# Trip schedule of the chunked x loads for the y table and of the ahead-of-time node chunks in the edge loop

A Trainium2 kernel in Tile, reviewed for correctness before it was run.

## The reference

~~~python
import numpy as np
import jax
import jax.numpy as jnp
def _softmax(x, axis=-1):
    return jax.nn.softmax(x, axis=axis)
def _gelu(x):
    return jax.nn.gelu(x, approximate=True)
def _silu(x):
    return jax.nn.silu(x)
def _sigmoid(x):
    return jax.nn.sigmoid(x)
def _layernorm(x, axis=-1, eps=1e-05):
    m = jnp.mean(x, axis=axis, keepdims=True)
    v = jnp.var(x, axis=axis, keepdims=True)
    return (x - m) / jnp.sqrt(v + eps)
def _scatter_add(tgt, idx, src, axis=0):
    return tgt.at[idx].add(src)
def _segment_sum(src, seg, n):
    return jax.ops.segment_sum(src, seg, n)
kernel_name = 'mk_gnn_resnorm_d1_gnn_r8_2c994b'
def setup_inputs(seed: int=0):
    np.random.seed(seed)
    _w = jnp.asarray
    def _rec_inputs():
        import jax
        import jax.numpy as jnp
        _gk = jax.random.key(seed)
        x = -0.0005121 + 1.001 * jax.random.normal(jax.random.fold_in(_gk, 1), (6250, 64), jnp.float32)
        _s = jax.random.randint(jax.random.fold_in(_gk, 2), (100000,), 0, 6250, jnp.int32)
        _d = jax.random.randint(jax.random.fold_in(_gk, 3), (100000,), 0, 6250, jnp.int32)
        _loop = jnp.arange(6250, dtype=jnp.int32)
        src = jnp.concatenate([_s, _d, _loop])
        dst = jnp.concatenate([_d, _s, _loop])
        _o = jnp.argsort(dst, stable=True)
        src = src[_o]
        dst = dst[_o]
        edge_attr_64 = 0.000189758 + 1.00013 * jax.random.normal(jax.random.fold_in(_gk, 12), (206250, 64), jnp.float32)
        return (x, src, dst, edge_attr_64)
    x, src, dst, edge_attr_64 = _rec_inputs()
    def _L0_gnn_setup():
        import jax, jax.numpy as jnp
        import numpy as np
        N_NODES = 6250
        N_EDGES = 100000
        IN_NODE = 64
        IN_EDGE = 64
        HIDDEN = 128
        OUT_NODE = 64
        def _linear_params(key, fan_in, fan_out):
            k1, k2 = jax.random.split(key)
            bound = 1.0 / np.sqrt(fan_in)
            W = jax.random.uniform(k1, (fan_out, fan_in), jnp.float32, -bound, bound)
            b = jax.random.uniform(k2, (fan_out,), jnp.float32, -bound, bound)
            return (W, b)
        key = jax.random.key(seed)
        ks = jax.random.split(key, 10)
        src_node_features = jax.random.normal(ks[0], (N_NODES, IN_NODE), jnp.float32)
        edge_index = jax.random.randint(ks[1], (2, N_EDGES), 0, N_NODES, dtype=jnp.int32).astype(jnp.int64)
        edge_attr = jax.random.normal(ks[2], (N_EDGES, IN_EDGE), jnp.float32)
        u = jax.random.normal(ks[3], (1, 16), jnp.float32)
        batch = jnp.zeros((N_NODES,), jnp.int64)
        W1a, b1a = _linear_params(ks[4], IN_NODE + IN_EDGE, HIDDEN)
        W1b, b1b = _linear_params(ks[5], HIDDEN, OUT_NODE)
        W2a, b2a = _linear_params(ks[6], IN_NODE + OUT_NODE, HIDDEN)
        W2b, b2b = _linear_params(ks[7], HIDDEN, OUT_NODE)
        Wr, br = _linear_params(ks[8], OUT_NODE + IN_NODE, OUT_NODE)
        return {'src_node_features': src_node_features, 'edge_index': edge_index, 'edge_attr': edge_attr, 'u': u, 'batch': batch, 'W1a': W1a, 'b1a': b1a, 'W1b': W1b, 'b1b': b1b, 'W2a': W2a, 'b2a': b2a, 'W2b': W2b, 'b2b': b2b, 'Wr': Wr, 'br': br}
    _L0_gnn_all = _L0_gnn_setup()
    _L0_gnn_in = {k: v for k, v in _L0_gnn_all.items() if k in ('u', 'W1a', 'b1a', 'W1b', 'b1b', 'W2a', 'b2a', 'W2b', 'b2b', 'Wr', 'br')}
    del _L0_gnn_all
    return {'x': x, 'src': src, 'dst': dst, 'edge_attr_64': edge_attr_64, 'L0_gnn_u': _L0_gnn_in['u'], 'L0_gnn_W1a': _L0_gnn_in['W1a'], 'L0_gnn_b1a': _L0_gnn_in['b1a'], 'L0_gnn_W1b': _L0_gnn_in['W1b'], 'L0_gnn_b1b': _L0_gnn_in['b1b'], 'L0_gnn_W2a': _L0_gnn_in['W2a'], 'L0_gnn_b2a': _L0_gnn_in['b2a'], 'L0_gnn_W2b': _L0_gnn_in['W2b'], 'L0_gnn_b2b': _L0_gnn_in['b2b'], 'L0_gnn_Wr': _L0_gnn_in['Wr'], 'L0_gnn_br': _L0_gnn_in['br']}
def reference(x, src, dst, edge_attr_64, L0_gnn_u, L0_gnn_W1a, L0_gnn_b1a, L0_gnn_W1b, L0_gnn_b1b, L0_gnn_W2a, L0_gnn_b2a, L0_gnn_W2b, L0_gnn_b2b, L0_gnn_Wr, L0_gnn_br):
    import jax
    import jax.numpy as jnp
    def _L0_gnn_ref(src_node_features, edge_index, edge_attr, u, batch, W1a, b1a, W1b, b1b, W2a, b2a, W2b, b2b, Wr, br):
        import jax, jax.numpy as jnp
        import numpy as np
        N_NODES = 6250
        N_EDGES = 100000
        IN_NODE = 64
        IN_EDGE = 64
        HIDDEN = 128
        OUT_NODE = 64
        def _linear_params(key, fan_in, fan_out):
            k1, k2 = jax.random.split(key)
            bound = 1.0 / np.sqrt(fan_in)
            W = jax.random.uniform(k1, (fan_out, fan_in), jnp.float32, -bound, bound)
            b = jax.random.uniform(k2, (fan_out,), jnp.float32, -bound, bound)
            return (W, b)
        n_nodes = src_node_features.shape[0]
        row, col = (edge_index[0], edge_index[1])
        msg = jnp.concatenate([src_node_features[col], edge_attr], axis=1)
        h = jax.nn.relu(msg @ W1a.T + b1a)
        h = h @ W1b.T + b1b
        sums = jax.ops.segment_sum(h, row, num_segments=n_nodes)
        counts = jax.ops.segment_sum(jnp.ones((h.shape[0],), h.dtype), row, num_segments=n_nodes)
        agg = sums / jnp.maximum(counts, 1.0)[:, None]
        z = jnp.concatenate([src_node_features, agg], axis=1)
        z = jax.nn.relu(z @ W2a.T + b2a)
        z = z @ W2b.T + b2b
        out = jnp.concatenate([z, src_node_features], axis=1) @ Wr.T + br
        return out
    edge_index = jnp.stack([src, dst])
    batch0 = jnp.zeros((6250,), jnp.int32)
    x = _layernorm(x + _L0_gnn_ref(x, edge_index, edge_attr_64, L0_gnn_u, batch0, L0_gnn_W1a, L0_gnn_b1a, L0_gnn_W1b, L0_gnn_b1b, L0_gnn_W2a, L0_gnn_b2a, L0_gnn_W2b, L0_gnn_b2b, L0_gnn_Wr, L0_gnn_br), axis=-1)
    return x
_drawn_inputs = setup_inputs
def setup_inputs(seed=0):
    import zlib
    import numpy as np
    out = dict(_drawn_inputs(seed))
    spreads = {}
    factors = {'edge_attr_64': 8.0,
     'L0_gnn_W1a': 8.0,
     'L0_gnn_b1a': 30.821,
     'L0_gnn_W1b': 8.0,
     'L0_gnn_b1b': 58.172,
     'L0_gnn_b2a': 28.271,
     'L0_gnn_b2b': 11.011,
     'L0_gnn_br': 4.291}
    for name, (base, spread) in spreads.items():
        noise = np.random.default_rng([zlib.crc32(name.encode()), seed]).standard_normal(out[name].shape)
        drawn = base * np.exp(spread * noise) if base else spread * noise
        out[name] = jnp.asarray(drawn.astype(out[name].dtype))
    for name, factor in factors.items():
        out[name] = (out[name] * factor).astype(out[name].dtype)
    return out
~~~

## The kernel before

This version deadlocked:

~~~text
DeadlockException: Deadlock detected!
Tile oh_510 (needed by I-511, InstMemset from kernel.py::731) is waiting for a slot of tag 'oh' (without tag= or offset=, a tile's tag is its name) of pool 'oh' (bufs=3); all of that tag's slots are held by oh_359, oh_362, oh_507.
If the tiles on a line above must be live at the same time, raise bufs= for their tag or give some of them another tag.
  line 1749, in kernel: with tile.TileContext(nc) as tc:
~~~

Parts that the change does not touch are left out, as marked.

~~~python
import math
from contextlib import ExitStack
import concourse.bass as bass
import concourse.tile as tile
from concourse import mybir
from concourse._compat import with_exitstack
from concourse.masks import make_identity
F32 = mybir.dt.float32
F32R = mybir.dt.float32r
BF16 = mybir.dt.bfloat16
I32 = mybir.dt.int32
U16 = mybir.dt.uint16
AF = mybir.ActivationFunctionType
ALU = mybir.AluOpType
PSUM = bass.MemoryType.PSUM
DRAM = bass.MemoryType.DRAM
P = 128
EPS = 1e-5
GRP = 52
SUB = 4
RUNS = 4
RED = 8
# ... lines 23 to 41 left out
):
    nc = tc.nc
    N, D = x.shape
    H = w1aT.shape[1]
    E = src.shape[0]
    NT = E // P
    NB = N // P + 1
    assert E % P == 0 and N % P != 0 and 2 * D == P and H == P
    NS = -(-(NT + NB) // (RUNS * RED)) * RUNS * RED
    RUN = NS // RUNS
    NPAD = NS - NT
    W = D + 2
    const = ctx.enter_context(tc.tile_pool(name="const", bufs=1))
    dram = ctx.enter_context(tc.tile_pool(name="dram", bufs=1, space=DRAM))
    rows = dram.tile([P * NS, W], F32, name="rows")
    sums = dram.tile([P * NS, D + 1], F32, name="sums")
    by_edge = ctx.enter_context(ExitStack())
    ep = by_edge.enter_context(tc.tile_pool(name="edge", bufs=1))
    src_i = ep.tile([P, NT], I32, name="src_i")
    nc.sync.dma_start(src_i, src.rearrange("(p t) -> p t", p=P))
    dst_i = ep.tile([P, NT], I32, name="dst_i")
    nc.scalar.dma_start(dst_i, dst.rearrange("(p t) -> p t", p=P))
    ident = const.tile([P, P], F32, name="ident")
    make_identity(nc, ident)
    iota_i = const.tile([P, P], I32, name="iota_i")
    nc.gpsimd.iota(iota_i, pattern=[[1, P]], base=0, channel_multiplier=0)
    iota = const.tile([P, P], F32, name="iota")
    nc.vector.tensor_copy(iota, iota_i)
    diff_i = const.tile([P, P], I32, name="diff_i")
    nc.gpsimd.iota(diff_i, pattern=[[1, P]], base=0, channel_multiplier=-1)
    before = const.tile([P, P], F32, name="before")
    nc.vector.tensor_scalar(before, diff_i, 0.0, None, op0=ALU.is_gt)
    ones = const.tile([P, P], F32, name="ones")
    nc.vector.memset(ones, 1.0)
    part_i = const.tile([P, 1], I32, name="part_i")
    nc.gpsimd.iota(part_i, pattern=[[0, 1]], base=0, channel_multiplier=NS)
    q = ep.tile([P, NPAD], F32, name="q")
    nc.gpsimd.iota(q, pattern=[[P, NPAD]], base=0, channel_multiplier=1, allow_small_or_imprecise_dtypes=True)
    t_f = ep.tile([P, NS], F32, name="t_f")
    nc.gpsimd.iota(t_f, pattern=[[1, NS]], base=0, channel_multiplier=0, allow_small_or_imprecise_dtypes=True)
    padrow = const.tile([P, W], F32, name="padrow")
    nc.vector.memset(padrow, 0.0)
    nc.vector.memset(padrow[:, D + 1 : D + 2], -1.0)
    eps = const.tile([P, 1], F32, name="eps")
    nc.vector.memset(eps, EPS)
    def load(ap, name):
        t = const.tile(list(ap.shape), F32, name=name)
        nc.scalar.dma_start(t, ap)
        return t
    def column(ap, name):
        t = const.tile([ap.shape[0], 1], F32, name=name)
        nc.scalar.dma_start(t, ap.rearrange("(p o) -> p o", o=1))
        return t
    def row(ap, name):
        t = const.tile([P, ap.shape[0]], F32, name=name)
# ... lines 97 to 106 left out
    mp = by_edge.enter_context(tc.tile_pool(name="msg", bufs=ahead + 1))
    edge_v = edge.rearrange("(p t) f -> p t f", p=P)
    msgs = {}
    def loads(g):
        msg = mp.tile([P, GRP, 2 * D], F32, name="msg")
# ... lines 112 to 123 left out
    hi = ep.tile([P, NT], BF16, name="hi")
    aux = ep.tile([P, NT, 2], F32, name="aux")
    rowidx = ep.tile([P, NT], I32, name="rowidx")
    padidx = ep.tile([P, NPAD], I32, name="padidx")
    keep = const.tile([P, NS], F32, name="keep")
    lastidx = const.tile([P, NB], I32, name="lastidx")
    cross = const.tile([P, RUNS - 1, NB], F32, name="cross")
    running = [const.tile([P, NB], F32, name=f"running{i}") for i in range(2)]
    def to_rows(idx, slot_i, n, pool):
        a = pool.tile([P, n], I32, name="slot_lo")
        nc.vector.tensor_scalar(a, slot_i, P - 1, None, op0=ALU.bitwise_and)
        b = pool.tile([P, n], I32, name="slot_hi")
        nc.vector.tensor_scalar(b, slot_i, 7, None, op0=ALU.arith_shift_right)
        nc.vector.scalar_tensor_tensor(idx, a, float(NS), b, op0=ALU.mult, op1=ALU.add)
    with tc.tile_pool(name="sort", bufs=1) as sp, tc.tile_pool(name="sort_ps", bufs=1, space=PSUM) as spp:
        tmp_i = sp.tile([P, NT], I32, name="tmp_i")
        nc.vector.tensor_scalar(tmp_i, src_i, 7, None, op0=ALU.arith_shift_right)
        nc.vector.tensor_copy(hi, tmp_i)
        lo_i = sp.tile([P, NT], I32, name="lo_i")
# ... lines 143 to 145 left out
        cnt = sp.tile([P, NB], F32, name="cnt")
        mask0 = sp.tile([P, NT], BF16, name="mask0")
# ... lines 148 to 151 left out
        ps = spp.tile([P, 2, NB], F32, name="cnt_ps")
        nc.tensor.matmul(ps[:, 0, :], before, cnt, start=True, stop=True)
        nc.tensor.matmul(ps[:, 1, :], ones, cnt, start=True, stop=True)
        total = sp.tile([P, NB], F32, name="total")
        nc.vector.tensor_copy(total, ps[:, 1, :])
        tiles_i = sp.tile([P, NB], I32, name="tiles_i")
        nc.vector.tensor_scalar(tiles_i, total, 1.0, float(P - 1), op0=ALU.max, op1=ALU.add)
        tiles_s = sp.tile([P, NB], I32, name="tiles_s")
        nc.vector.tensor_scalar(tiles_s, tiles_i, 7, None, op0=ALU.arith_shift_right)
        tiles = sp.tile([P, NB], F32, name="tiles")
        nc.vector.tensor_copy(tiles, tiles_s)
        ends = sp.tile([P, NB], F32, name="ends")
        nc.vector.tensor_tensor_scan(ends, ones[:, :NB], tiles, 0.0, op0=ALU.mult, op1=ALU.add)
        starts = sp.tile([P, NB], F32, name="starts")
# ... lines 166 to 168 left out
        last = sp.tile([P, NB], F32, name="last")
        nc.vector.tensor_scalar(last, ends, -1.0, None, op0=ALU.add)
        part_f = sp.tile([P, 1], F32, name="part_f")
        nc.vector.tensor_copy(part_f, part_i)
        nc.vector.tensor_scalar(lastidx, last, part_f, None, op0=ALU.add)
        pads = sp.tile([P, NB], F32, name="pads")
        nc.vector.scalar_tensor_tensor(pads, tiles, float(P), total, op0=ALU.mult, op1=ALU.subtract)
        padend = sp.tile([P, NB], F32, name="padend")
        nc.vector.tensor_tensor_scan(padend, ones[:, :NB], pads, 0.0, op0=ALU.mult, op1=ALU.add)
        padstart = sp.tile([P, NB], F32, name="padstart")
        nc.vector.tensor_sub(padstart, padend, pads)
        pslot = sp.tile([P, NPAD], F32, name="pslot")
        nc.vector.tensor_copy(pslot, q)
        pedge = sp.tile([P, NPAD], F32, name="pedge")
# ... lines 183 to 187 left out
        pslot_i = sp.tile([P, NPAD], I32, name="pslot_i")
# ... lines 189 to 202 left out
    CH = min(8, ngrp)
    with (
        tc.tile_pool(name="slot", bufs=2) as slp,
        tc.tile_pool(name="slot1", bufs=1) as slp1,
        tc.tile_pool(name="orow", bufs=2) as op,
        tc.tile_pool(name="ew", bufs=3) as ew,
        tc.tile_pool(name="eps", bufs=2, space=PSUM) as eps_p,
    ):
        one16 = slp1.tile([P, CH * GRP], U16, name="one16")
        nc.vector.memset(one16, 1)
        state = {"i": 0}
        def slots(c0, c1):
# ... lines 215 to 217 left out
            slot = slp1.tile([P, n], F32, name="slot", padded_shape=[P, CH * GRP])
            for b in range(NB):
                mask = slp.tile([P, n], U16, name="mask", padded_shape=[P, CH * GRP])
                nc.vector.tensor_scalar(mask, hi[:, c0:c1], float(b), None, op0=ALU.is_equal)
                scan = slp.tile([P, n], F32, name="scan", padded_shape=[P, CH * GRP])
# ... lines 223 to 231 left out
            slot_i = slp1.tile([P, n], I32, name="slot_i", padded_shape=[P, CH * GRP])
# ... lines 233 to 243 left out
        def edges(g):
            msg = msgs.pop(g)
            orow = op.tile([P, GRP, W], F32, name="orow")
            nc.scalar.copy(orow[:, :, D:], aux[:, g * GRP : (g + 1) * GRP, :])
            for k0 in range(0, GRP, SUB):
                tr = eps_p.tile([P, SUB * P], F32, name="tr")
                for j in range(SUB):
                    nc.tensor.transpose(tr[:, j * P : (j + 1) * P], msg[:, k0 + j, :], ident)
                mT = ew.tile([P, SUB * P], F32, name="mT")
                nc.vector.tensor_copy(mT, tr)
                p1 = eps_p.tile([P, SUB * P], F32, name="p1")
                nc.tensor.matmul(p1, w1a_t, mT, start=True, stop=True)
                h1 = ew.tile([P, SUB * P], F32, name="h1")
                nc.scalar.activation(h1, p1, AF.Relu, bias=b1a_t)
                p2 = eps_p.tile([P, SUB, D], F32, name="p2")
# ... lines 259 to 283 left out
    NF = N // P
    REM = N - NF * P
    np_ = ctx.enter_context(tc.tile_pool(name="node", bufs=1))
    zin = np_.tile([P, NB, 2 * D], F32, name="zin")
# ... lines 288 to 290 left out
    agg = np_.tile([P, NB, D + 1], F32, name="agg")
    ends_at = np_.tile([P, RUNS, D + 1], F32, name="ends_at")
    rows_v = rows.rearrange("(p r t) f -> p r t f", p=P, r=RUNS)
    sums_v = sums.rearrange("(p r t) f -> p r t f", p=P, r=RUNS)
    with (
        tc.tile_pool(name="rd", bufs=3) as rp,
        tc.tile_pool(name="rd_ps", bufs=6, space=PSUM) as rpp,
    ):
        was = None
        for t0 in range(0, RUN, RED):
            rt = rp.tile([P, RUNS, RED, W], F32, name="rt")
            nc.sync.dma_start(rt, rows_v[:, :, t0 : t0 + RED, :])
            oh = rp.tile([P, RUNS, RED, P], F32, name="oh")
# ... lines 304 to 309 left out
            acc = rp.tile([P, RUNS, RED, D + 1], F32, name="acc")
            for j in range(RED):
                ps = rpp.tile([P, RUNS, D + 1], F32, name="sum_ps")
# ... lines 313 to 326 left out
    with (
        tc.tile_pool(name="node1", bufs=1) as n1,
        tc.tile_pool(name="nw", bufs=3) as nw,
        tc.tile_pool(name="nw_ps", bufs=2, space=PSUM) as nps,
    ):
# ... lines 332 to 338 left out
        for r in range(RUNS - 1):
            part = n1.tile([P, NB, D + 1], F32, name="part")
# ... lines 341 to 347 left out
        xb = n1.tile([P, NB, D], F32, name="xb")
        nc.vector.tensor_add(xb, zin[:, :, :D], br_t[:, None, :].to_broadcast([P, NB, D]))
        rc = n1.tile([P, NB], F32, name="rc")
        y = n1.tile([P, NB, D], F32, name="y")
        mv = n1.tile([P, NB, 2], F32, name="mv")
        for b0 in range(0, NB, SUB):
            n = min(SUB, NB - b0)
            bs = slice(b0, b0 + n)
            nc.vector.tensor_scalar(rc[:, bs], agg[:, bs, D], 1.0, None, op0=ALU.max)
            nc.vector.reciprocal(rc[:, bs], rc[:, bs])
            nc.vector.tensor_tensor(
                zin[:, bs, D:], agg[:, bs, :D], rc[:, bs, None].to_broadcast([P, n, D]), op=ALU.mult
            )
            tr = nps.tile([P, SUB * P], F32, name="ntr")
            for j in range(n):
                nc.tensor.transpose(tr[:, j * P : (j + 1) * P], zin[:, b0 + j, :], ident)
            zT = nw.tile([P, SUB * P], F32, name="zT")
            nc.vector.tensor_copy(zT[:, : n * P], tr[:, : n * P])
            p1 = nps.tile([P, SUB * P], F32, name="np1")
            nc.tensor.matmul(p1[:, : n * P], w2a_t, zT[:, : n * P], start=True, stop=True)
            z1 = nw.tile([P, SUB * P], F32, name="z1")
            nc.scalar.activation(z1[:, : n * P], p1[:, : n * P], AF.Relu, bias=b2a_t)
            p2 = nps.tile([D, SUB * P], F32, name="np2")
            nc.tensor.matmul(p2[:, : n * P], w2b_t, z1[:, : n * P], start=True, stop=True)
            z2 = nw.tile([D, SUB * P], F32, name="z2")
            nc.scalar.activation(z2[:, : n * P], p2[:, : n * P], AF.Identity, bias=b2b_t)
            p3 = nps.tile([P, SUB, D], F32, name="np3")
            for j in range(n):
                js = slice(j * P, (j + 1) * P)
                nc.tensor.matmul(p3[:, j, :], z2[:, js], wrz_t, start=True, stop=False)
                nc.tensor.matmul(p3[:, j, :], zT[:D, js], wrx_t, start=False, stop=True)
            nc.vector.tensor_add(y[:, bs, :], p3[:, :n, :], xb[:, bs, :])
            st = nw.tile([P, SUB, 6], F32, name="st")
            for j in range(n):
                nc.vector.bn_stats(st[:, j, :], y[:, b0 + j, :])
                nc.vector.bn_aggr(mv[:, b0 + j, :], st[:, j, :])
        rstd = n1.tile([P, NB], F32, name="rstd")
        nc.scalar.activation(rstd, mv[:, :, 1], AF.Sqrt, bias=eps)
        nc.vector.reciprocal(rstd, rstd)
        for b in range(NB):
            nc.vector.tensor_scalar(
                y[:, b, :], y[:, b, :], mv[:, b, 0:1], rstd[:, b : b + 1], op0=ALU.subtract, op1=ALU.mult
            )
        nc.sync.dma_start(out[: NF * P].rearrange("(b p) f -> p b f", p=P), y[:, :NF, :])
        nc.sync.dma_start(out[NF * P :], y[:REM, NF, :])
NG = 13
WIN = 60
STEP = 43
EPOCHS = (114, 8, 2)
NEAR = 8
HEAD = 117
NEXT = 468
FULL = ((3, 6, 9, 12), (1,), ())
BIG = 2.0**20
LATE = 3
RD = 6
SUMS, TILES = 3, 12
SEG = 9
PRE, AHEAD_FROM, EVERY = 9, 10, 2
RATES = {0: 55, 2: 20, 3: 20}
RING = 7
ROWS, EDGES, READS = 4, 4, 9
SPREAD = 4.8
EARLY = 30
CLEAR = 12
LEAD = 2
JOIN, JOINS, MIX, MARKS = 3, 3, 4, 3
JOIN_FROM, JOIN_TO = 2, 110
SLOTS, WHOLE = 3, 42
SPARE = 42
OVER = 4
OVERS = 6
PACED = range(PRE, 123)
SIDES, ENATS, CHUNK = 2, 2, 2
NODES = 8
BANK = 512
def order_of(ngr):
    return [i * STEP % ngr for i in range(ngr)]
@with_exitstack
def fast_path(
    ctx: ExitStack,
    tc: tile.TileContext,
    flag: bass.AP,
    xT: bass.AP,
    srcT: bass.AP,
    dst: bass.AP,
    first: bass.AP,
    edgeT: bass.AP,
    edgeJ: bass.AP,
    dstJ: bass.AP,
    w1b: bass.AP,
    w2b: bass.AP,
    w1aT: bass.AP,
    b1a: bass.AP,
    w1bT: bass.AP,
    b1b: bass.AP,
    w2aT: bass.AP,
    b2a: bass.AP,
    w2bT: bass.AP,
    b2b: bass.AP,
    wrT: bass.AP,
    br: bass.AP,
    out: bass.AP,
):
    nc = tc.nc
    D, N = xT.shape
    H = w1aT.shape[1]
    NT = srcT.shape[1]
    E = NT * P
    NB = N // P + 1
    NGR = NT // NG
    REM = N - (NB - 1) * P
    NE = len(EPOCHS)
    W = H + 2
    BLK = NG
    HALF = -(-NB // 2)
    COLS = BLK + JOINS
    T = COLS + 1
    MAIN, MID = WHOLE * SLOTS, (NB - WHOLE) * SLOTS
    FIXED = MAIN + MID
    SORTED = FIXED + SPARE
    PITCH = SORTED + SORTED % 2
    Q = MAIN
    JT = JOINS * JOIN
    assert JOIN * WHOLE == JOIN * SPARE == 2 * JOIN * MID == Q and Q + 2 == P
    WIDE = D + WIN
    AGAIN = (JOIN_FROM + OVER + EPOCHS[0]) // 2
# ... lines 475 to 500 left out
    NJOIN = join_at[-1]
# ... lines 502 to 553 left out
    NSORT = JOIN * NJOIN
    GROUPS = -(-NSORT // P)
# ... lines 556 to 562 left out
    PADT = 2
    const = ctx.enter_context(tc.tile_pool(name="fconst", bufs=1))
    dram = ctx.enter_context(tc.tile_pool(name="fdram", bufs=1, space=DRAM))
    for e, ep_ in enumerate(epochs):
# ... lines 567 to 569 left out
        ep_.rows = dram.tile([ep_.trash + NB * ep_.stride, W], F32, name=f"rows{e}")
    fixed.rows = [dram.tile([GROUPS * P * n, W], F32, name=f"fixed{n}") for n in (MAIN, MID)]
    relt = dram.tile([NGR, NG * P], BF16, name="relt")
    ytab = dram.tile([NB * P, H], F32, name="ytab")
    nqs = dram.tile([P, NB * P], F32, name="nqs")
    xrs = dram.tile([P, NB, D], F32, name="xrs")
    by_edge = ctx.enter_context(ExitStack())
    ep = by_edge.enter_context(tc.tile_pool(name="fedge", bufs=1))
    base_i = const.tile([1, NGR], I32, name="base_i")
    nc.sync.dma_start(base_i, first.rearrange("(o g) -> o g", o=1))
    rt_all = ep.tile([P, READS, RD * W], F32, name="rt")
# ... lines 581 to 585 left out
    near_i = const.tile([P, NEAR], I32, name="near_i")
    nc.sync.dma_start(near_i[D:WIDE, :], first[:NEAR].rearrange("(o g) -> o g", o=1).to_broadcast([WIN, NEAR]))
    def load(ap, name):
        t = const.tile(list(ap.shape), F32, name=name)
        nc.sync.dma_start(t, ap)
        return t
    def column(ap, name):
        t = const.tile([ap.shape[0], 1], F32, name=name)
        nc.sync.dma_start(t, ap.rearrange("(p o) -> p o", o=1))
        return t
    w1x_t = const.tile([D + 1, H], F32, name="w1x_t")
    nc.scalar.dma_start(w1x_t[:D, :], w1aT[:D])
    nc.scalar.dma_start(w1x_t[D:, :], b1a.rearrange("(o p) -> o p", o=1))
    MV = 5
    mvs = const.tile([P, MV, W + 2], F32, name="mv")
# ... lines 601 to 603 left out
    rel_j = const.tile([P, NGR, JT], BF16, name="rel_j")
# ... lines 605 to 612 left out
    ones = const.tile([P, P], F32, name="ones")
    nc.vector.memset(ones, 1.0)
    part_i = const.tile([P, 1], I32, name="part_i")
    nc.gpsimd.iota(part_i, pattern=[[0, 1]], base=0, channel_multiplier=1)
    part_f = const.tile([P, 1], F32, name="part_f")
    nc.vector.tensor_copy(part_f, part_i)
    nc.gpsimd.memset(near[: D + 1], 1.0)
    for e, ep_ in enumerate(epochs):
        ep_.tot = const.tile([P, 2 * HALF], F32, name=f"tot{e}")
    win_i = const.tile([1, NGR], I32, name="win_i")
    nc.vector.tensor_scalar(win_i, base_i, float(N - WIN), None, op0=ALU.min)
    lohi = ep.tile([P, 2, NGR, COLS], BF16, name="lohi")
    lo, hi = lohi[:, 0], lohi[:, 1]
    rowidx = ep.tile([P, RING * COLS], I32, name="rowidx")
# ... lines 627 to 634 left out
    ident = const.tile([P, P], F32, name="ident")
# ... lines 636 to 641 left out
    padrow = const.tile([P, PADT * W], F32, name="padrow")
    nc.gpsimd.memset(padrow, 0.0)
    eps = const.tile([P, 1], F32, name="eps")
    nc.gpsimd.memset(eps, EPS)
    part = const.tile([P, NB, H + 1], F32, name="part")
    with (
        tc.tile_pool(name="orow", bufs=1) as op,
        tc.tile_pool(name="oh", bufs=3) as ohp,
        tc.tile_pool(name="slotp", bufs=1, space=PSUM) as slpp,
        tc.tile_pool(name="hps", bufs=1, space=PSUM) as hpp,
    ):
        class Places:
            def __init__(self, n):
                self.free = [hpp.tile([P, BANK], F32, name=f"h_ps{i}") for i in range(n)]
# ... lines 656 to 662 left out
            def kept(self, shape):
                return self.free[0], self.tile(shape, F32, "h_ps", hold=True)
        hp = Places(5)
        by_slot = ctx.enter_context(ExitStack())
        rp = by_slot.enter_context(tc.tile_pool(name="rhs", bufs=1))
        slp = by_slot.enter_context(tc.tile_pool(name="slot", bufs=2))
        slp1 = by_slot.enter_context(tc.tile_pool(name="slot1", bufs=1))
        slm = by_slot.enter_context(tc.tile_pool(name="joinp", bufs=4))
        orows = [op.tile([P, BLK, W], F32, name=f"orow{i}") for i in range(ROWS)]
        for r in orows:
            nc.gpsimd.memset(r[:, :, H], 1.0)
        sorts = [op.tile([P, JOINS * SLOTS + 2, W], F32, name=f"sorted{i}") for i in range(2)]
        overs = [op.tile([P, JOINS, W + 2], F32, name=f"over{i}") for i in range(OVERS)]
# ... lines 676 to 679 left out
        rhss = [rp.tile([P, NG * P], F32, name=f"rhs{i}") for i in range(EDGES)]
        class Top:
            def __init__(self, name):
                self.held = ctx.enter_context(ExitStack())
                self.pool = self.held.enter_context(tc.tile_pool(name=name, bufs=1))
            def tile(self, shape, dtype, name):
                return self.pool.tile(shape, dtype, name=name)
        def join_top():
            t = Top("join")
            t.marks = [t.tile([P, JOIN, PITCH], F32R, f"marks{i}") for i in range(MARKS)]
            t.sides = [t.tile([P, JT, P], F32R, f"side{i}") for i in range(SIDES)]
            t.rests = [t.tile([P, JT, P], F32R, f"rest{i}") for i in range(SIDES)]
            t.enats = [t.tile([P, JT, D], F32, f"enat{i}") for i in range(ENATS)]
            t.rjs = [t.tile([P, JT * SORTED], F32, f"rj{i}") for i in range(1)]
            t.xin = t.tile([P, CHUNK * P], F32, "xin")
            t.nx = t.tile([P, CHUNK * (P + D)], F32, "nx")
# ... lines 696 to 702 left out
        def last_top():
            top.held.close()
            t = Top("late")
            t.x = [t.tile([P, SUMS * P], F32, f"x_late{i}") for i in range(NODES)]
            t.xr = [t.tile([P, SUMS, D], F32, f"xr{i}") for i in range(NODES)]
# ... lines 708 to 718 left out
        out_of = const.tile([P, 2], F32, name="out_of")
        nc.vector.memset(out_of, 0.0)
        at_i = const.tile([NGR, 1], I32, name="at_i")
        at_f = const.tile([NGR, 1], F32, name="at_f")
        x_of = {}
        def load_x(c):
            b0 = c * TILES
            n = min(TILES, NB - b0)
            have = min(N, (b0 + n) * P) - b0 * P
            x_of[c] = ohp.tile([P, TILES, P], F32, name="oh")
# ... lines 729 to 744 left out
        def joined_places():
            at_j = hp.tile([P, NGR], F32, name="h_ps")
# ... lines 747 to 759 left out
        def y_rows(c):
            b_hi = min(NB, (c + 1) * TILES)
            for b0 in range(c * TILES, b_hi, SUB):
                n = min(SUB, b_hi - b0)
                ps = hp.tile([P, SUB, H], F32, name="h_ps")
                for j in range(n):
                    b = b0 + j
                    nc.tensor.matmul(
                        ps[:, j, :], x_of[c][: D + 1, b - c * TILES, :], w1x_t, start=True, stop=True
                    )
                nc.scalar.copy(part[:, b0 : b0 + n, :H], ps[:, :n, :])
# ... lines 771 to 773 left out
        steady = slpp.tile([P, 512], F32, name="ramp")
        ramp = steady[:, : P // 2].bitcast(BF16)
        RAMP = P // 2
# ... lines 777 to 779 left out
        from_win = const.tile([P, 1], F32, name="from_win")
# ... lines 781 to 794 left out
        before_w = const.tile([P, P], BF16, name="before_w")
# ... lines 796 to 798 left out
        less_ones = const.tile([P, P], BF16, name="less_ones")
        nc.vector.memset(less_ones, -1.0)
        less_before = const.tile([P, P], BF16, name="less_before")
# ... lines 802 to 805 left out
        cnts = [slpp.tile([P, BANK], F32, name=f"cnt_ps{i}") for i in range(2)]
        z_ps, near_f = (steady[:, RAMP + 2 + HALF * T + a :][:, :n] for a, n in ((0, JT), (JT, NEAR)))
        assert RAMP + 2 + HALF * T + JT + NEAR <= BANK
        NQB = 2 * HALF
# ... lines 810 to 813 left out
        NBAD = 15 + 5 * NE + 2 * sum(map(len, FULL))
        bad = const.tile([P, NBAD], F32, name="bad")
        nc.vector.memset(bad, 0.0)
        codes = const.tile([P, PITCH], F32, name="codes")
# ... lines 818 to 828 left out
        def wrong(tot, tiles, sign, pool):
            for b0, b1 in ((0, NB - 1), (NB - 1, NB)):
                assert len(set(tiles[b0:b1])) == 1
                if tiles[b0] > 0:
                    over = pool.tile([P, NB], F32, name="over")
# ... lines 834 to 838 left out
        for ep_ in epochs:
            ep_.room = const.tile([P, NB], F32, name=f"room{ep_.name}{ep_.first}")
# ... lines 841 to 843 left out
        def too_many(tot, ep_, pool):
            over = pool.tile([P, NB], F32, name="over")
# ... lines 846 to 857 left out
        def bins_of(k):
# ... lines 859 to 864 left out
            had = slp.tile([P, 2 * HALF * t], BF16, name="had", padded_shape=[P, 2 * HALF * T])
            by_bin = oh.rearrange("p (b t) -> p b t", t=t)
            if j0:
                joh = johs[k] = slp.tile([P, j0, NQB], BF16, name="joh", padded_shape=[P, JT, NQB])
# ... lines 869 to 884 left out
        def carried(k):
            t = counted(k) + 1
            oh = ohs[k] = slp.tile([P, 2 * HALF * t], BF16, name="bins", padded_shape=[P, 2 * HALF * T])
# ... lines 888 to 916 left out
        def join_places(k):
            n = JOIN * joined(k)
            at = slm.tile([P, JT], F32, name="z_at")[:, :n]
            nc.vector.tensor_reduce(at, ranks(k), axis=mybir.AxisListType.X, op=ALU.max)
            more = slm.tile([P, JT], BF16, name="z_more")[:, :n]
# ... lines 922 to 929 left out
        def slots(k):
# ... lines 931 to 933 left out
            if at == 0:
                m = min(ep_.end - k, SEG)
                state["bin"] = slp1.tile([P, SEG, COLS], F32, name="bin_at")
# ... lines 937 to 950 left out
            row = slp.tile([P, 2, T], F32, name="row")[:, : len(v), :n]
# ... lines 952 to 966 left out
            if k + 1 == EARLY:
                early = slp1.tile([P, 2 * HALF], F32, name="full")
                by_now(early)
                wrong(early, epochs[0].low, ALU.is_gt, slp)
            for st in ep_.full:
                if k + 1 == st.at:
                    full = slp1.tile([P, 2 * HALF], F32, name="full")
                    by_now(full)
                    wrong(full, st.hi, ALU.is_lt, slp)
            if k + 1 == ep_.end:
                by_now(ep_.tot)
                if (ep_.end - ep_.first) * BLK > 255:
                    most = slp.tile([P, 2 * HALF], F32, name="most")
# ... lines 980 to 1005 left out
        def sort(k, t0):
            n = min(2, JOIN * joined(k) - t0)
            ps = hp.tile([P, BANK], F32, name="h_ps")
# ... lines 1009 to 1025 left out
        def join_rows(k):
# ... lines 1027 to 1031 left out
            for i in range(g):
                ps = hp.tile([P, BANK], F32, name="h_ps")
# ... lines 1034 to 1038 left out
            ps = hp.tile([P, BANK], F32, name="h_ps")
# ... lines 1040 to 1043 left out
            ps = hp.tile([P, BANK], F32, name="h_ps")
# ... lines 1045 to 1101 left out
        def window(g):
            ps = hp.tile([P, H], F32, name="h_ps")
# ... lines 1104 to 1115 left out
        def hidden(k, parts):
            rhs, _, m = made[k]
            for k0, n in parts:
                ps = hp.tile([P, SUB, H], F32, name="h_ps")
# ... lines 1120 to 1127 left out
        def scatter(k):
# ... lines 1129 to 1131 left out
            def behind_clears(s, is_first):
                if k == EARLY and is_first:
                    for c in cleared:
                        tc.add_manual_dep(
# ... lines 1136 to 1142 left out
            def ones_(j):
# ... lines 1144 to 1162 left out
                if later:
                    tc.add_manual_dep(
# ... lines 1165 to 1202 left out
        def read(k, st, b0, nb, t0, n):
# ... lines 1204 to 1226 left out
            for t in of:
                if t not in scattered:
                    continue
                tc.add_manual_dep(
# ... lines 1231 to 1235 left out
        def nodes_of(reads):
            res, at_tile = ohp.tile([P, TILES, P], F32, name="oh"), 0
# ... lines 1238 to 1262 left out
        def groups_of(stage):
# ... lines 1264 to 1266 left out
            for b in range(NB):
                if size(b) == 0:
                    continue
                if not runs or len(runs[-1]) == SUMS or sum(map(size, runs[-1])) + size(b) > TILES:
                    runs.append([])
                runs[-1].append(b)
# ... lines 1273 to 1370 left out
        def centred(w):
            n = w.shape[0]
            mean = slp.tile([P, 1], F32, name="mean")[:n]
# ... lines 1374 to 1385 left out
        def nodes_ahead(b0):
            n, cols = nodes_cols(b0)
            xin = top.xin
            ps = hp.tile([P, CHUNK * (P + D)], F32, name="h_ps")
# ... lines 1390 to 1396 left out
        def nodes_store(b0):
# ... lines 1398 to 1401 left out
            )
        nodes_at = {AHEAD_FROM + EVERY * i: b0 for i, b0 in enumerate(range(0, NB, CHUNK))}
        assert JOIN_FROM - 3 < AHEAD_FROM - 1 and max(nodes_at) < JOIN_TO
        in_order = ctx.enter_context(ExitStack())
        in_order.enter_context(
# ... lines 1407 to 1419 left out
        counts_of(0, *bins_of(0))
        columns(0)
        slots(0)
        for k, ep_ in enumerate(epoch_of):
            if k + 3 < NGR:
                made[k + 3] = group(k + 3)
            if k + 2 < NGR:
                join_edges(k + 2)
            due = len(issued) + len(marked) + len(to_issue)
            to_issue += groups_at[k]
            j0 = JOIN * joined(k)
            after = joined(k + 1) if k + 1 < NGR else 0
            if k + 2 < NGR and k > 0:
                carried(k + 2)
            if joined(k):
                marks(k, 0)
                collect(0)
            if k == 1:
                join_consts()
            if k == 0:
                low_bits(k)
                hidden(k, ((0, 4), (4, 3), (7, 3), (10, 3)))
                window(1)
                columns(1)
                carried(1)
                ahead = bins_of(1)
            if k + 1 < NGR:
                counts_of(k + 1, *ahead)
            if k == 0:
                carried(k + 2)
            *parts, last_part = {0: ((0, 4), (4, 3), (7, 3), (10, 3)), 2: ((6, 4), (10, 3)), 3: ((9, 4),)}[joined(k)]
            if k > 0:
                low_bits(k)
                hidden(k, parts)
            if k > 0 and joined(k - 1):
                join_rows(k - 1)
                made.pop(k - 1)
            if joined(k):
                g = sum_first(k) if due > 0 else None
            for i in range(1, joined(k)):
                marks(k, i)
            if after:
                side(k + 1, 0)
            if k + 2 < NEAR:
                window(k + 2)
            if k == JOIN_TO + 2:
                top = last_top()
            if 0 <= k - JOIN_TO - 3 < NODES:
                load_nodes(k - JOIN_TO - 3)
            if k == 0:
                load_places()
                for c in range(3):
                    load_x(c)
            if k == 1:
                load_dst()
            if k == 2:
                for c in range(3, -(-NB // TILES)):
                    load_x(c)
            if k + 2 < NGR:
                columns(k + 2)
                ahead = bins_of(k + 2)
            if k == JOIN_FROM - 1:
                joined_places()
            if after:
                join_ranks(k + 1)
                side(k + 1, 1)
            if k == NEAR - 5:
                nc.sync.dma_start(src_i[:, HEAD:], srcT[:, HEAD:])
            if k in bins_at:
                bins(*bins_at[k])
            if k in range_at:
                i, o = range_at[k]
                nc.vector.tensor_reduce(out_of[:NGR, i : i + 1], rel, axis=mybir.AxisListType.X, op=o)
            if k == 1:
                wn1b, wn2b = load(w1b, "wn1b"), load(w2b, "wn2b")
                b1b_c, b2b_c = column(b1b, "b1b_c"), column(b2b, "b2b_c")
                w2x_t = const.tile([D + 1, H], F32, name="w2x_t")
                nc.sync.dma_start(w2x_t[:D, :], w2aT[:D])
                nc.sync.dma_start(w2x_t[D:, :], b2a.rearrange("(o p) -> o p", o=1))
                w2m_t = load(w2aT[D:], "w2m_t")
                wrz_t = load(wrT[:D], "wrz_t")
                wrx_t = const.tile([D + 1, D], F32, name="wrx_t")
                nc.sync.dma_start(wrx_t[:D, :], wrT[D:])
                nc.sync.dma_start(wrx_t[D:, :], br.rearrange("(o p) -> o p", o=1))
            if k == 4:
                wps = hp.tile([P, P], F32, name="h_ps")
                nc.tensor.matmul(wps, wn1b, w2m_t, start=True, stop=True)
                wam_t = const.tile([P, P], F32, name="wam_t")
                nc.vector.tensor_copy(wam_t, wps)
                wps = hp.tile([P, D], F32, name="h_ps")
                nc.tensor.matmul(wps, wn2b, wrz_t, start=True, stop=True)
                wzz_t = const.tile([P, D], F32, name="wzz_t")
                nc.vector.tensor_copy(wzz_t, wps)
                centred(wzz_t)
                wps = hp.tile([P, H + D], F32, name="h_ps")
                nc.tensor.matmul(wps[D : D + 1, :H], b1b_c, w2m_t, start=True, stop=True)
                nc.tensor.matmul(wps[D : D + 1, H:], b2b_c, wrz_t, start=True, stop=True)
                nc.vector.tensor_add(w2x_t[D:, :], w2x_t[D:, :], wps[D : D + 1, :H])
                nc.vector.tensor_add(wrx_t[D:, :], wrx_t[D:, :], wps[D : D + 1, H:])
                nc.vector.tensor_add(wrx_t[:D, :], wrx_t[:D, :], ident[:D, :D])
                centred(wrx_t)
            if k == 5:
                wps = hp.tile([P, D + 1], F32, name="h_ps")
                nc.tensor.transpose(wps, w2x_t, ident[: D + 1, : D + 1])
                w2x_r = top.nx[:, : D + 1]
                nc.vector.tensor_copy(w2x_r, wps)
                wps = hp.tile([P, D], F32, name="h_ps")
                nc.tensor.matmul(wps[: D + 1, :], w2x_r, wzz_t, start=True, stop=True)
                nc.vector.tensor_add(wrx_t, wrx_t, wps[: D + 1, :])
                nc.vector.tensor_scalar(w2x_t, w2x_t, -1.0, None, op0=ALU.mult)
            if k - 1 in nodes_at:
                nodes_store(nodes_at[k - 1])
            if k in nodes_at:
                nodes_ahead(nodes_at[k])
            if k + 1 in nodes_at:
                nodes_load(nodes_at[k + 1])
            if k == EARLY:
                clear_rest()
            if k in clears:
                clear(*clears[k])
            issue(k)
            if not joined(k):
                g = sum_first(k) if due > 0 else None
            if k + 1 < NGR:
                slots(k + 1)
            if after:
                join_places(k + 1)
                side(k + 1, 2)
            if k > 0:
                hidden(k, (last_part,))
            for t in range(0, JOIN * joined(k), 2):
                sort(k, t)
                if after and t == 2:
                    join_past(k + 1)
            if after and not joined(k):
                join_past(k + 1)
            if k + 2 < NGR:
                columns(k + 2, 1)
            if after:
                join_at_slots(k + 1)
            if g and joined(k):
                sum_rest(k, g)
                issue(k)
            if not joined(k):
                made.pop(k)
            if g and not joined(k):
                sum_rest(k, g)
                issue(k)
            if k > 0 and joined(k - 1):
                join_store(k - 1)
            if k >= LEAD:
                scatter(k - LEAD)
            for i in range(1, due):
                sum_next(k)
                issue(k)
            if due == 0:
                collect(0)
            if k == 1:
                y_rows(0)
            if k == 2:
                y_rows(1)
                y_rows(2)
            if k == 3:
                for c in range(3, -(-NB // TILES)):
                    y_rows(c)
                places_in_windows()
        for k in range(NGR - LEAD, NGR):
            scatter(k)
        to_issue += groups_at[NGR]
        issue(NGR)
        while issued or marked:
            sum_next(NGR)
            issue(NGR)
        NF = N // P
        with tc.tile_pool(name="nw2", bufs=2) as nw2, tc.tile_pool(name="nw", bufs=3) as nw, tc.tile_pool(
            name="nw1", bufs=1
        ) as nw1, tc.tile_pool(name="nw5", bufs=5) as nw5:
            class Nodes:
                def __init__(self, g, i):
                    self.b0, self.nb = g.b0, g.nb
                    self.bins = slice(g.b0, g.b0 + g.nb)
                    self.nq, self.xr, self.i = top.x[i % NODES][:, : g.nb * P], top.xr[i % NODES], i
                def means(self):
                    rc = nw.tile([P, SUMS], F32, name="rc")[:, : self.nb]
                    nc.vector.tensor_scalar(rc, part[:, self.bins, H], 1.0, None, op0=ALU.max)
                    nc.vector.reciprocal(rc, rc)
                    self.rc = rc
                def scaled(self):
                    self.agg = nw2.tile([P, SUMS, H], F32, name="agg")
                    nc.gpsimd.tensor_tensor(
                        self.agg[:, : self.nb, :], part[:, self.bins, :H],
                        self.rc[:, :, None].to_broadcast([P, self.nb, H]), op=ALU.mult,
                    )
                def turned(self):
                    tr = hp.tile([P, SUMS * P], F32, name="h_ps")
                    for j in range(self.nb):
                        nc.tensor.transpose(tr[:, j * P : (j + 1) * P], self.agg[:, j, :], ident)
                    self.aT = nw2.tile([P, SUMS * P], F32, name="aT")[:, : self.nb * P]
                    nc.scalar.copy(self.aT, tr[:, : self.nb * P])
                def layer(self):
                    p1 = hp.tile([P, SUMS * P], F32, name="h_ps")[:, : self.nb * P]
                    nc.tensor.matmul(p1, wam_t, self.aT, start=True, stop=True)
                    nc.vector.tensor_max(self.nq, self.nq, p1)
                def residual(self):
                    p3 = hp.tile([P, SUMS, D], F32, name="h_ps")
                    for j in range(self.nb):
                        nc.tensor.matmul(p3[:, j, :], self.nq[:, j * P : (j + 1) * P], wzz_t, start=True, stop=True)
                    y = self.y = nw5.tile([P, SUMS, D], F32, name="y")
                    nc.vector.tensor_add(y[:, : self.nb, :], p3[:, : self.nb, :], self.xr[:, : self.nb, :])
                    load_nodes(self.i + NODES)
                def squares(self):
                    self.ssq = nw.tile([P, SUMS], F32, name="ssq")
                    if self.i + 5 >= len(last_groups) and (len(last_groups) - self.i) % 2 == 0:
                        sq = nw2.tile([P, SUMS, D], F32, name="sqs")[:, : self.nb, :]
                        y = self.y[:, : self.nb, :]
                        nc.vector.tensor_tensor(sq, y, y, op=ALU.mult)
                        nc.vector.tensor_reduce(
                            self.ssq[:, : self.nb], sq, axis=mybir.AxisListType.X, op=ALU.add
                        )
                        return
                    for j in range(self.nb):
                        sq = nw2.tile([P, D], F32, name="sq")
                        nc.scalar.activation(sq, self.y[:, j, :], AF.Square, accum_out=self.ssq[:, j : j + 1])
                def written(self):
                    n, b0 = self.nb, self.b0
                    rstd = nw.tile([P, SUMS], F32, name="rstd")
# ... lines 1646 to 1659 left out
            root = nw1.tile([P, 1], F32, name="root")
# ... lines 1661 to 1683 left out
            past = nw1.tile([P, 1], F32, name="past")
            nc.vector.tensor_scalar(past, part_f, float(REM), None, op0=ALU.is_ge)
            cnt_all = nw1.tile([P, NB], F32, name="cnt_all")
            sum_all = nw1.tile([P, 1], F32, name="sum_all")
# ... lines 1688 to 1695 left out
            none = nw1.tile([P, NB], F32, name="none")
# ... lines 1697 to 1702 left out
            sum_bad = nw1.tile([P, 1], F32, name="sum_bad")
# ... lines 1704 to 1708 left out
_WEIGHTS = ["W1a", "b1a", "W1b", "b1b", "W2a", "b2a", "W2b", "b2b", "Wr", "br"]
def kernel(**inputs):
# ... lines 1711 to 1741 left out
    ap = {
        k: nc.dram_tensor(k, a.shape, mybir.dt.from_np(a.dtype), kind="ExternalInput").ap()
# ... lines 1744 to 1746 left out
    out = nc.dram_tensor("out_dram", x.shape, F32, kind="ExternalOutput").ap()
    weights = [ap[k] for k in _WEIGHTS]
    with tile.TileContext(nc) as tc:
        with tc.tile_pool(name="flag", bufs=1) as fp:
            flag = fp.tile([P, 1], I32, name="flag")
# ... lines 1752 to 1759 left out
~~~

## The change

The edge loop of `fast_path` loads x in five chunks of `TILES` blocks through the three-slot `oh` pool and turns them into the y table with `y_rows`. The last two chunks are now loaded at the end of trip 2, after `y_rows(1)` and `y_rows(2)` have consumed theirs, so that slots are free when they are needed. The ahead-of-time node work starts at trip 8 instead of 10 and runs every trip instead of every second one, so it finishes early in the loop.

~~~diff
--- before.py
+++ after.py
@@ -402,9 +402,9 @@
 LATE = 3
 RD = 6
 SUMS, TILES = 3, 12
 SEG = 9
-PRE, AHEAD_FROM, EVERY = 9, 10, 2
+PRE, AHEAD_FROM, EVERY = 9, 8, 1
 RATES = {0: 55, 2: 20, 3: 20}
 RING = 7
 ROWS, EDGES, READS = 4, 4, 9
 SPREAD = 4.8
@@ -1471,11 +1471,8 @@
                 for c in range(3):
                     load_x(c)
             if k == 1:
                 load_dst()
-            if k == 2:
-                for c in range(3, -(-NB // TILES)):
-                    load_x(c)
             if k + 2 < NGR:
                 columns(k + 2)
                 ahead = bins_of(k + 2)
             if k == JOIN_FROM - 1:
@@ -1578,8 +1575,10 @@
                 y_rows(0)
             if k == 2:
                 y_rows(1)
                 y_rows(2)
+                for c in range(3, -(-NB // TILES)):
+                    load_x(c)
             if k == 3:
                 for c in range(3, -(-NB // TILES)):
                     y_rows(c)
                 places_in_windows()
~~~

## The check

The check is the build for the chip, then a run in the instruction-level simulator with its race detector on. The run must end, and the outputs must be finite and agree with the reference within bounds. The ways it can end:

A. it passes
B. a data race: two accesses to the same memory (SBUF, PSUM or DRAM) that nothing orders, a PSUM bank conflict among them
C. a semaphore race: a wait that different increments can meet, or an increment or clear that is not ordered with a wait and can change what the wait sees
D. deadlock or hang: instructions wait on each other for ever, whether the build finds the cycle, the simulator stops, or the run times out
E. NaN or inf turns up in an output or on the way
F. wrong values: finite, but they differ from the reference by more than the check allows
G. a read of memory that was never written or still holds another tile's data, or an access out of bounds
H. the build refuses the kernel: no space, an operand or instruction that the hardware rules do not allow, or a check of the builder such as low-precision accumulation
I. the chip stops the program with an error

## The review, before the run

**Slots of tag `oh` (bufs=3).** N = 6250 gives NB = 49, and TILES = 12 gives five chunks, c = 0..4. Trip 0 writes chunks 0, 1 and 2 and fills all three slots. `y_rows(0)` at the end of trip 1 frees one.

In the old order trip 2 called `load_x(3)` and `load_x(4)` before `y_rows(1)`. Chunk 3 took chunk 0's slot, and chunk 4 needed chunk 1's slot, whose last reader came later in the ordered stream. The message fits this: the holders are oh_359, oh_362 (chunks 1 and 2) and oh_507 (chunk 3), and oh_510 (chunk 4) waits.

In the new order every reader of chunks 0, 1 and 2 precedes both loads, so three slots can be released and two are needed. Their readers are `y_rows(3)` and `y_rows(4)` at the end of trip 3. The remaining visible user of the tag is `res` in `nodes_of`, which serves the reads of sums. Those should come well after trip 3, when the x chunks are gone.

**Use before load.** `x_of[3]` and `x_of[4]` are filled at the end of trip 2 and read at the end of trip 3, before `places_in_windows()`. `window(k + 2)` under `if k + 2 < NEAR` covers groups up to 7 and appears to use the preloaded `near` data. Group 8 is built at trip 5 by `made[k + 3] = group(k + 3)`. The whole y table has been written in program order by then. Padding of the partial chunk is in unchanged code.

**Node schedule.** `range(0, NB, CHUNK)` has 25 entries, so `nodes_at` runs over trips 8..32. The assert holds: JOIN_FROM - 3 = -1 < 7, and 32 < 110. Loads run in trips 7..31 and stores in trips 9..33. `load_nodes` first runs at trip 113, long after the last store to `nqs` and `xrs`.

**Single buffers `top.xin` and `top.nx`.** With EVERY = 1 one trip contains, in this order, `nodes_store(nodes_at[k - 1])`, `nodes_ahead(nodes_at[k])` and `nodes_load(nodes_at[k + 1])`.
- The store's DMA reads `nx` before `nodes_ahead` overwrites it.
- The matmuls read `xin` before the next load overwrites it.
- Both are write-after-read pairs on tracked tiles, so Tile emits the waits.
- The DMA page of the Trainium skill puts a fixed cost of about 2 µs on a transfer. The trip of slack that EVERY = 2 gave is gone, so a stall is possible but not a race.

**Weights needed at trip 8.** `w2x_t`, `wrx_t` and `wzz_t` are finished under `if k == 4` and `if k == 5`. The scratch use `w2x_r = top.nx[:, : D + 1]` is also in trip 5. Starting at 8 leaves both behind.

**PSUM.** `nodes_ahead` takes `hp.tile([P, CHUNK * (P + D)])`, which is 384 fp32 and fits a 512-word bank. It now draws one more bank from the rotation of five in odd trips and in trip 8. A value left unheld across it could be overwritten. The visible users consume their bank within one function, and `kept` withholds a bank that must live longer. The old schedule already placed `nodes_ahead` at the same point of even trips 10..58. Sums spanning `sum_first` to `sum_rest` need `due > 0`, which is unlikely before the first epoch ends at trip 114.

**Numerics, shapes, space.** No operand, dtype, tile size or pool changes. The chunk order is the same, so the last chunk (b0 = 48, n = 1) sees the same `xin` history.

**Least trust.** The least certain place is the ordered scheduling region after trip 2. The earlier build stopped at I-511, so its failure says nothing about later slot waits. The denser bank rotation in odd trips comes second. No later cycle shows up: the `bins` tiles (bufs=2) for k and k+1 are dead and live respectively when `carried(k + 2)` allocates, and the node buffers are not rotating slots.

Chances: A 0.72, B 0.04, C 0.01, D 0.12, E 0.01, F 0.04, G 0.02, H 0.03, I 0.01.

Forecast: A.

## The result

The version passed the check. It also gave the right result on a Trainium2 chip.

## Why

**The slots of tag `oh`.** The failed build decides this place. NB is 49 and `TILES` is 12, so there are five chunks. The pool is `tc.tile_pool(name="oh", bufs=3)`.

In code order before the change:
- Trip 0 writes chunks 0, 1 and 2.
- `y_rows(0)` at the end of trip 1 is the visible last reader of chunk 0.
- Trip 2 writes chunk 3, then chunk 4.
- Only after that do `y_rows(1)` and `y_rows(2)` come.

The message fits that order. The holders oh_359 and oh_362 are three apart, as are the holder oh_507 and the waiter oh_510. Of the tag's uses in view, the `load_x` calls are the early ones, so the waiter is read as chunk 4 and the holders as chunks 1, 2 and 3. The waiter stands in code before the readers that would free chunk 1 or chunk 2. The reads of chunk 3 in view are in trip 3.

After the change the loop `load_x(c)` for chunks 3 and 4 follows `y_rows(2)`. Three slots have then had their last readers placed ahead of the loads, and two are needed. By count, a place between `y_rows(1)` and `y_rows(2)` would also do, with no slot to spare (not run). The version that failed had both loads ahead of `y_rows(1)`.

**Loads ahead of their use.** `y_rows(c)` reads `x_of[c]` in trip 3, one trip after the new load. Moving the loads behind that loop would leave `x_of[3]` unset, which is a build error (not run). The y table is still complete, in program order, by the end of trip 3. Group 8 is the first past the `NEAR` windows, and trip 5 builds it with `made[k + 3] = group(k + 3)`.

**Weights ahead of the node work.** Twenty-five chunks now occupy trips 8 to 32. `w2x_t`, `wrx_t` and `wzz_t` get their last visible changes under `if k == 4` and `if k == 5`. The scratch `w2x_r = top.nx[:, : D + 1]` also belongs to trip 5. `AHEAD_FROM = 4` would still pass the assert (-1 < 3). The first chunk would then come before the folding in trip 5, and if `nodes_ahead` uses those weights, the values would be wrong with no error (not run).

**One `xin` and one `nx`.** In each trip `nodes_store(nodes_at[k - 1])` comes before `nodes_ahead(nodes_at[k])`, and that before `nodes_load(nodes_at[k + 1])`. The old chunk leaves `nx` before the next is computed, and `xin` is read before it is refilled. Tile turns this order into waits. Swapping the first two would store the new chunk's values at the old chunk's place (not run). With `EVERY = 2` those two calls never met in one trip, so this order now matters.

**End of the window.** The last store is in trip 33. `last_top` replaces the pool in trip 112, and `load_nodes` starts in trip 113.

**What stays open.** The lines under `in_order` are left out, so what kept the matmuls of `y_rows(1)` behind the waiting memset is not shown. The bodies of `nodes_load`, `nodes_ahead`, `nodes_store` and `Places.tile` are left out too, so which of them reads or writes `xin` and `nx` is taken mostly from names and shapes. That no PSUM place is overwritten before it is read rests on the passed check, not on a line. Both edits arrived together, so no run tells what the denser node schedule does alone. The deadlock message names only the `oh` tiles, so it ties the failure to the chunk loads.

## On a chip

The simulator pass was followed by a right result on a Trainium2 chip, so correctness there rests on that stated run. Neither result shows whether the single `xin` and `nx` now make the loop stall: "DMA: Bandwidth & Descriptors" of the Trainium skill gives a transfer a fixed cost of about 2 µs, and no timing is shown.

## The review in hindsight

The forecast was right. The deciding step was the slot count: "In the new order every reader of chunks 0, 1 and 2 precedes both loads, so three slots can be released and two are needed." It followed from placing the five loads and the `y_rows` calls in code order and checking that order against the holders in the message.

Two supports were weaker than they read. "The old schedule already placed `nodes_ahead` at the same point of even trips 10..58" takes comfort from a version that never built, so nothing had been shown to work in those trips. Also, `due > 0` was called "unlikely before the first epoch ends at trip 114", while the visible `for st in ep_.full:` with `if k + 1 == st.at:` suggests stages inside an epoch. Neither changed the forecast, and the review did name the bank rotation as its second doubt.

## What to carry to other kernels

When loads through a rotating pool move, list the first writes of the tag and the last reads in code order, and count the slots whose last read already lies behind each new first write. A load placed before the reads that free its slot can deadlock the build, as the earlier version did. When per-trip work on single buffers is made denser, check the order of store, compute and load inside one trip, and that the first trip still lies behind the last change to the operands.
